# A change to a kernel

A Trainium2 kernel in raw Bass. Each change is traced through the code before it is run; then its result is given, and at the end why.

## The inputs

From the reference program:

~~~python
kernel_name = 'mk_xattn_ffn_d1_seqx_r4_38bf6c'
~~~

The reference program's inputs, by name, type and shape:

~~~text
x: float32 [4, 1024, 256]
ctx_1024: float32 [4, 154, 256]
L0_xattn_Wq: float32 [256, 256]
L0_xattn_Wk: float32 [256, 256]
L0_xattn_Wv: float32 [256, 256]
L0_xattn_Wp: float32 [256, 256]
L0_xattn_bp: float32 [256]
L0_xattn_ln_g: float32 [16]
L0_xattn_ln_b: float32 [16]
L0_ffn_W_gate_router: float32 [256, 8]
L0_ffn_expert_bias: float32 [8]
L0_ffn_Wg: float32 [8, 256, 192]
L0_ffn_Wu: float32 [8, 256, 192]
L0_ffn_Wd: float32 [8, 192, 256]
L0_ffn_Wg_s: float32 [256, 192]
L0_ffn_Wu_s: float32 [256, 192]
L0_ffn_Wd_s: float32 [192, 256]
~~~

## The kernel

This version passes the check below. Parts that the changes do not touch are left out, as marked.

~~~python
from contextlib import ExitStack
import concourse.bass as bass
from concourse import mybir
from concourse.bass import ds
import numpy as np
F32 = mybir.dt.float32
F16 = mybir.dt.float16
I32 = mybir.dt.int32
ALU = mybir.AluOpType
ACT = mybir.ActivationFunctionType
AX = mybir.AxisListType.X
P = 128
B, N, D = 4, 1024, 256
M, H, HD = 154, 16, 16
KC = D // P
GH = 4
G = H // GH
GW = GH * HD
KT = B + 1
R_ = M - P
CH = GH + 1
TT = 2
QH = 512
NB = B * N // QH
UNITS = NB * G
PIECES = B * N // (TT * P)
EARLY = 3
LATE = PIECES - 2
TILES = B * N // P
E, F = 8, 192
FC = 2
FP = F // FC
SLOTS = 2 * TILES + E
ROW = D + 4
SCALE = 8.0 / HD
EPS = 1e-5
GUARD = 64.0
NOWHERE = B * N
SPARE = (SLOTS - 2 * TILES) * P
QUADS = TILES // 4
PARTS = 4
PT = TILES // PARTS
PP = PIECES // PARTS
REGION = B * N + P
NOROW = E * REGION
ROWS = NOROW + SPARE
BIG = 1e30
BASE = 16
def quads(eng, tiles, body):
    body(0)
    with eng.Fori(1, tiles // 4 - 1) as a:
        body(a)
    body(tiles // 4 - 1)
def more(a, tiles):
    return not (isinstance(a, int) and a == tiles // 4 - 1)
def build(nc, x, xT, ctxT, wq, wkv, wp, bp, ln_g, ln_b, centre, ident, ident16, own, wr, wgu, wd, wgu_s, wd_s, e_bias, tri_c, rev_c, reg_c, tok_c, tst_c, fill_c,
          gate_c, x2_cols, sorted_rows, out):
    ctx = ExitStack()
    with ctx:
        def sb(name, shape, dt=F32):
            return ctx.enter_context(nc.sbuf_tensor(name, shape, dt))
        def ps(name, shape, dt=F32):
            return ctx.enter_context(nc.psum_tensor(name, shape, dt))
        def sem(name):
            return ctx.enter_context(nc.semaphore(name))
        def views(memory, *shapes):
            at, out_ = 0, []
            for shape in shapes:
                n_ = int(np.prod(shape))
                v_ = memory[:, at:at + n_]
                if len(shape) == 2:
                    v_ = v_.rearrange("p (a b) -> p a b", a=shape[0])
                if len(shape) == 3:
                    v_ = v_.rearrange("p (a b c) -> p a b c", a=shape[0], b=shape[1])
                out_.append(v_)
                at += n_
            return out_
# ... lines 78 to 89 left out
        XR = sb("XR", [P, TILES, ROW])
        LGT = sb("LGT", [P, PP // 2, P])
# ... lines 92 to 95 left out
        VS = sb("VS", [P, B, H, 2 * HD])
        VR = sb("VR", [P, B, G, GW])
        ON = sb("ON", [P, 2, 2 * HD])
        OR_ = sb("OR", [P, GH, HD])
# ... lines 100 to 103 left out
        OTT = sb("OTT", [P, 3, QH])
        rec = sb("rec", [P, 2, QH])
        xstat = sb("xstat", [P, EARLY * TT, 6])
        xmv = sb("xmv", [P, EARLY * TT, 2])
        qeps = sb("qeps", [P, EARLY * TT])
        route = sb("route", [P, 2 * P + 3 * E + TILES + 9 * PT * E + 8 * PT + 3 * E + 4 * PT + 2 * TILES])
        qss = sb("qss", [P, 2, TT * H])
        qln = sb("qln", [P, 2, TT * H])
        qr = sb("qr", [P, 2, TT * H])
        nq = sb("nq", [P, TT, G, GH, HD])
        qs = sb("qs", [P, TT, G, GH, 2, HD], F16)
        ostat = sb("ostat", [P, TT, 6])
        omv = sb("omv", [P, TT, 2])
        oln = sb("oln", [P, TT])
        orr = sb("orr", [P, TT])
        late_mv = sb("late_mv", [P, PIECES - LATE, TT, 2])
        late_r = sb("late_r", [P, PIECES - LATE, TT])
        pmem = attn[:, 0:2 * CH * QH]
        Pb = pmem.rearrange("p (a c n) -> p a c n", a=2, c=CH)
        qT = attn[:, 2 * CH * QH:].bitcast(F16).rearrange("p (a g n) -> p a g n", a=3, g=G)
        k_words = 2 * G * KT * P // 2
        KT_ = scores_in[:, 0:k_words].bitcast(F16).rearrange("p (l g n) -> p l g n", l=2, g=G)
        KR = scores_in[:, k_words:].bitcast(F16).rearrange("p (l g b n) -> p l g b n", l=2, g=G, b=B)
# ... lines 127 to 145 left out
        x_col, act_g, h_in, h_col = views(scores_in[:, :], (4, D), (4, F), (2, F), (4, D))
        x_row, y_out = views(VS[:, :, :, :].rearrange("p b h d -> p (b h d)"), (4, ROW), (4, D)) if False else (
            views(VS[:, :, :, :].rearrange("p b h d -> p (b h d)"), (4, ROW))[0], VR[:, :, :, :].rearrange("p b g d -> p (b g) d").rearrange(
                "p (k q) d -> p k (q d)", k=4))
# ... lines 150 to 156 left out
        v_in = sem("v_in")
        x_early = [sem(f"x_early{n}") for n in range(EARLY)]
        wq_in = sem("wq_in")
        g_in = sem("g_in")
# ... lines 161 to 182 left out
        kt_act = sem("kt_act")
        kr_set = sem("kr_set")
        gu_in = sem("gu_in")
        gu_ln = sem("gu_ln")
        gu_rt = sem("gu_rt")
        k_u = sem("k_u")
        u_all = sem("u_all")
        guarded = sem("guarded")
        b_rem = sem("b_rem")
        pre = sem("pre")
        u_ready = sem("u_ready")
        sq_ready = sem("sq_ready")
        qv_ready = sem("qv_ready")
        qr_ready = sem("qr_ready")
        qs_ready = sem("qs_ready")
        qt_ready = sem("qt_ready")
        q_done = sem("q_done")
        q_hi = sem("q_hi")
        nq_ready = sem("nq_ready")
        act_q = sem("act_q")
        act_o = sem("act_o")
        s_ready = sem("s_ready")
        exp_done = sem("exp_done")
        pv_ready = sem("pv_ready")
        pv_norm = sem("pv_norm")
        d_log = sem("d_log")
        d_rec = sem("d_rec")
        bias_done = sem("bias_done")
        y_ready = sem("y_ready")
        ov_ready = sem("ov_ready")
        or_ready = sem("or_ready")
        o_done = sem("o_done")
        x2_ready = sem("x2_ready")
        x2t_ready = sem("x2t_ready")
        x2t_sb = sem("x2t_sb")
        lg_ready = sem("lg_ready")
        x2t_st = [sem("x2t_st0"), sem("x2t_st1")]
# ... lines 220 to 252 left out
        def gate_bank(k):
            return bankS[:, k % 2, :]
        def down_bank(k):
            return bankS[:, 2 + k % 2, 0:D]
        def row_bank(h):
            return (bankV[:, :], bankD[:, :])[h]
        late = range(LATE, PIECES)
        late_bank = [bankV[:, :], bankD[:, :]]
        block = ctx.enter_context(nc.Block())
        def aside(eng):
            eng.sem_inc(aside_n[eng.engine], 1)
        squares = lambda n: X2T[:, n, :] if n < 2 else nq[:, :, :, :, :].rearrange("p t g j d -> p (t g j d)")
        q_bank = lambda n: bankR[:, :] if n == 1 else bankQ[:, :]
        halves = [(hl, g) for hl in range(2) for g in range(G)]
        turn_bank = [bankS[:, 3, :], bankV[:, :], bankD[:, :]]
# ... lines 268 to 272 left out
        def _(sp):
# ... lines 274 to 279 left out
            for dst, src in ((gb[:, 0, :], ln_g.partition_broadcast(P)), (gb[:, 1, :], ln_b.partition_broadcast(P)),
                             (own_sb[:], own), (id16[:], ident16)):
                sp.dma_start(dst, src).then_inc(g_in, 16)
            sp.dma_start(X1[:, 0:EARLY * TT, :], x_t[:, 0:EARLY * TT]).then_inc(x_rows[0], 16)
            for k in range(KC):
                sp.dma_start(c_x[:, k, KT * P:], ctxT[k * P:(k + 1) * P, KT * P:]).then_inc(v_in, 16)
            for dst, src in ((bp_sb[:], bp.partition_broadcast(P)), (id32[:], ident), (wp_sb[:], wp.rearrange("(k p) n -> p k n", p=P)),
                             (wr_sb[:], wr.rearrange("(k p) n -> p k n", p=P))):
                sp.dma_start(dst, src).then_inc(c_in, 16)
            for b, (t0, t1) in enumerate(((EARLY * TT, 16), (16, TILES))):
                sp.dma_start(X1[:, t0:t1, :], x_t[:, t0:t1]).then_inc(x_rows[b + 1], 16)
            for dst, src in ((tri, tri_c[0]), (ones, tri_c[1]), (ebias, e_bias.partition_broadcast(P)), (rev, rev_c), (region, reg_c), (carry, reg_c),
# ... lines 292 to 296 left out
            def store(m):
                sp.wait_ge(x2t_sb, m + 1)
                sp.dma_start(x2_cols[m], X2T[:, m % 2, :]).then_inc(x2t_st[m % 2], 16)
# ... lines 300 to 310 left out
            def load_shared(a):
                if a >= 2:
                    sp.wait_ge(s_gu, 3 * a - 3)
                for h in range(2):
                    if a < QUADS - 1:
                        sp.wait_ge(x2t_st[h], 16 * (a + 1))
                    sp.dma_start(xs_col[:, a % 2, 2 * h:2 * h + 2], x2_cols[2 * a + h].rearrange("p (t c) -> p t c", t=2)).then_inc(s_ld[a % 2], 16)
            out_t = out[0:B * N].rearrange("(t p) d -> p t d", p=P)
            def set_out(a):
                sp.wait_ge(s_yd, 2 * a + 2)
                sp.dma_start(out_t[:, 4 * a:4 * a + 4], X1[:, 4 * a:4 * a + 4]).then_inc(out_set, 16)
            def spare_rows(e):
                at = sp.value_load(spare_at[0:1, e:e + 1], min_val=0, max_val=NOROW - P)
                sp.dma_start(sorted_rows.rearrange("s p r -> (s p) r")[ds(at, P), :], fill_c[0]).then_inc(spare_in, 16)
# ... lines 325 to 349 left out
            def load_rows(a):
                for h in range(2):
                    if not isinstance(a, int) or a >= 1:
                        sp.wait_ge(f_xt["e"], 2 * a + (h - 1))
                        sp.wait_ge(e_dst, 2 * a + (h - 1))
                    aside(sp)
                    for k in (2 * h, 2 * h + 1):
                        at = sp.value_load(rowt[0:1, ds(4 * a + k, 1)], min_val=0, max_val=ROWS // P - 1)
                        sp.dma_start(x_row[:, k], sorted_rows[ds(at, 1), :, :].rearrange("o p r -> p (o r)")).then_inc(f_ld["e"][h], 16)
# ... lines 359 to 362 left out
        def _(pool):
            for n in range(EARLY):
                pool.dma_start(early_x[n], xT.rearrange("(k p) t -> p k t", p=P)[:, :, 256 * n:256 * (n + 1)]).then_inc(x_early[n], 16)
            def load(n):
                pool.wait_ge(u_ready, 1 if n == EARLY + 1 else n - 1)
                pool.dma_start(x_in[:, n % 2, :, :], xT.rearrange("(k p) t -> p k t", p=P)[:, :, 256 * n:256 * (n + 1)]).then_inc(x_ld[n % 2], 16)
            for a_ in range(2):
# ... lines 370 to 372 left out
            pool.memset(VS[:, :, :, :], 0.0).then_inc(v_zero, 1)
            load(EARLY + 1)
            load(EARLY)
            pool.wait_ge(k_norm, 1)
            pool.wait_ge(k_co, 1)
# ... lines 378 to 380 left out
            for a_ in range(2):
                pool.wait_ge(k_hl, a_ + 1)
                last = pool.tensor_tensor(khl[:, 1, :, :, a_, :], keys_h, khl[:, 0, :, :, a_, :], ALU.subtract)
            last.then_inc(k_hl, 2)
            pool.wait_ge(k_hl, 4)
# ... lines 386 to 404 left out
            def biased(m):
                pool.wait_ge(qv_ready, m + 1)
                pool.tensor_tensor(X1[:, TT * m:TT * m + TT], X1[:, TT * m:TT * m + TT],
                                   bp_sb[:, :].unsqueeze(1).to_broadcast([P, TT, D]), ALU.add).then_inc(bias_done, 1)
            pool.wait_ge(kr_set, GH)
            for b in range(3):
                pool.wait_ge(x_rows[b], 16)
            pool.wait_ge(c_in, 16 * 4)
            for i in range(4):
                at = SPARE // 4 * i
                pool.dma_start(out[B * N + at:B * N + at + SPARE // 4].rearrange("(a p) d -> a p d", p=P), fill_c[2 * i:2 * i + 2, :, 0:D]).then_inc(y_st[i], 16)
            n_scat = [0]
            def scatter(rows, index):
                pool.indirect_dma_start(sorted_rows.rearrange("s p r -> (s p) r"), bass.IndirectOffsetOnAxis(ap=index, axis=0), rows, None,
                                        bounds_check=ROWS - 1, oob_is_err=False).then_inc(scat[n_scat[0] % 4], 16)
                n_scat[0] += 1
            def landed():
                for s in scat:
                    pool.wait_ge(s, 16 * (n_scat[0] // 4))
            def scattered(c, j):
                t, k = PT * c + j // 2, j % 2
                scatter(XR[:, t, :], pos[:, k, t:t + 1])
            for m in range(PIECES):
                biased(m)
                n = m + EARLY + 1
                if m >= 1 and n < PIECES:
                    load(n)
                if m >= PIECES - 5 and m < PIECES - 1:
                    pool.wait_ge(placed, 1)
                    pool.wait_ge(x2_ready, PP)
                    for j in range(4 * (m - PIECES + 5), 4 * (m - PIECES + 6)):
                        pool.wait_ge(pv_ready, UNITS // 2 + 2 + j // 2)
                        scattered(0, j)
            pool.wait_ge(placed, 2)
            pool.wait_ge(x2_ready, 2 * PP)
            for j in range(2 * PT):
                pool.wait_ge(pv_ready, min(UNITS, UNITS - 4 + j // 3))
                scattered(1, j)
            pool.wait_ge(placed, 3)
            pool.wait_ge(x2_ready, 3 * PP)
            for j in range(2 * PT):
                if j % 4 == 0:
                    landed()
                scattered(2, j)
# ... lines 449 to 456 left out
            for k in range(4):
                pool.wait_ge(y_st[k], BASE)
            pool.wait_ge(routed, 1)
            for i in range(SLOTS):
                pool.wait_ge(f_yd["e"], i + 1)
                if i >= 3:
                    pool.wait_ge(y_st[(i - 3) % 4], BASE + 16 * ((i - 3) // 4 + 1))
                for k in range(min(i, 2)):
                    landed = pool.value_load(gate[0:1, k, i:i + 1], min_val=BASE, max_val=BASE + 4 * SLOTS)
                    pool.wait_ge(y_st[(i - 1 - k) % 4], landed)
                    aside(pool)
                pool.indirect_dma_start(out, bass.IndirectOffsetOnAxis(ap=dest[:, i:i + 1], axis=0), y_out[:, i % 4], None,
                                        bounds_check=B * N + SPARE - 1, oob_is_err=True, compute_op=ALU.add).then_inc(y_st[i % 4], 16)
        @block.scalar
        def _(act):
            act.preload_act_table_set("natural_log_exp_and_others")
            def square(n):
                act.wait_ge(u_ready, n + 1)
                if n >= 2:
                    act.wait_ge(qs_ready, n)
                act.activation(squares(n), q_bank(n), ACT.Square).then_inc(sq_ready, 1)
            def root(n):
                act.wait_ge(qv_ready, n + 1)
                if n >= 2:
                    act.wait_ge(qs_ready, n - 1)
                act.activation(qln[:, n % 2], qss[:, n % 2], ACT.Ln).then_inc(act_q, 1)
                act.wait_ge(act_q, n + 1)
                act.activation(qr[:, n % 2], qln[:, n % 2], ACT.Exp, scale=-0.5).then_inc(qr_ready, 1)
            def high(n):
                act.wait_ge(nq_ready, n + 1)
                if n >= 1:
                    act.wait_ge(qt_ready, n)
                act.activation(qs[:, :, :, :, 0, :].rearrange("p t g j d -> p (t g j) d"),
                               nq[:, :, :, :, :].rearrange("p t g j d -> p (t g j) d"), ACT.Copy).then_inc(q_hi, 1)
            def columns_out(n):
                act.wait_ge(qt_ready, n + 1)
                act.activation(qT[:, (n // 2) % 3, :, 256 * (n % 2):256 * (n % 2) + 256],
                               q_bank(n).bitcast(F16).rearrange("p (g t) -> p g t", g=G), ACT.Copy).then_inc(q_done, 1)
            def turned(i):
                hl, g = halves[i]
                act.wait_ge(kt_rd, i + 1)
                act.activation(KT_[:, hl, g, :], turn_bank[i % 3].bitcast(F16)[:, 0:KT * P], ACT.Copy).then_inc(kt_act, 1)
            def value_rows(b2):
                act.wait_ge(v_rd, b2 + 1)
                act.wait_ge(v_zero, 1)
                src = value_bank[b2 % 3].rearrange("p (b h a d) -> p b h a d", b=2, a=2, d=HD)
                dst = VS[:, 2 * b2:2 * b2 + 2].rearrange("p b (h a) d -> p b h a d", a=2)
                for a_ in range(2):
                    act.activation(dst[:, :, :, a_, a_ * HD:(a_ + 1) * HD], src[:, :, :, a_, :], ACT.Copy).then_inc(v_rows, 1)
# ... lines 506 to 522 left out
            act.activation(khat_f, ktmp_f, ACT.Square).then_inc(k_sq, 1)
            high(0)
            turned(1)
            turned(3)
            columns_out(0)
            high(1)
            square(2)
            columns_out(1)
# ... lines 531 to 536 left out
            turned(7)
            high(2)
            columns_out(2)
            def exps(u, chunks):
                n, g = divmod(u, G)
                b = n // 2
                if u == 0 and 0 in chunks:
                    act.wait_ge(guarded, 2)
                if u >= 2 and 0 in chunks:
                    act.wait_ge(pv_ready, u - 1)
                for c in chunks:
                    act.wait_ge(s_ready, 2 * u + (1 if c < GH else 2))
                    act.activation(Pb[:, u % 2, c, :], bankS[:, c % GH, :], ACT.Exp,
                                   bias=bias[:, b, GH * g + c:GH * g + c + 1] if c < GH else biasR[:, b, g:g + 1]).then_inc(exp_done, 1)
            def denominators(u):
                act.wait_ge(pv_ready, u + 2)
                if u >= 2:
                    act.wait_ge(pv_norm, u)
                act.activation(rec[:, 0], bankD[:, :], ACT.Ln).then_inc(d_log, 1)
                act.wait_ge(d_log, u // 2 + 1)
                act.activation(rec[:, 0], rec[:, 0], ACT.Exp, scale=-1.0).then_inc(d_rec, 1)
            def out_root(m):
                act.wait_ge(ov_ready, m + 1)
                act.activation(oln[:, :], omv[:, :, 1], ACT.Ln).then_inc(act_o, 1)
                act.wait_ge(act_o, m + 1)
                act.activation(orr[:, :], oln[:, :], ACT.Exp, scale=-0.5).then_inc(or_ready, 1)
            def out_columns(m):
                act.wait_ge(x2t_ready, m + 1)
                if m >= 2:
                    act.wait_ge(x2t_st[m % 2], 16 * (m // 2))
                act.activation(X2T[:, m % 2, :], bankR[:, :], ACT.Copy).then_inc(x2t_sb, 1)
            def logit_exps(c):
                if c >= 1:
                    act.wait_ge(r_tot, c)
                act.wait_ge(lt_ready, c + 1)
                rows = (bankR if c < PARTS - 1 else bankD)[:, 0:PT * 32].rearrange("p (t e) -> p t e", e=32)
                act.activation(ex, rows[:, :, 0:E], ACT.Exp, scale=-1.0).then_inc(r_exp, 1)
            for n in range(NB):
                for g in range(G):
                    u, pc = G * n + g, q_piece(n, g)
                    if g % 2 == 0:
                        m = 2 * n - 3 + g // 2
                        exps(u, (0, 1))
                        if m >= 0:
                            out_root(m)
                        exps(u, (2, 3))
                        if u >= 2:
                            denominators(u - 2)
                        exps(u, (4,))
                        if m >= 0:
                            out_columns(m)
                        c, step = divmod(m, PP)
                        if c >= 1 and step == 0:
                            logit_exps(c - 1)
                        if pc < PIECES:
                            square(pc)
                    else:
                        exps(u, (0,))
                        if pc < PIECES:
                            root(pc)
                            exps(u, (1,))
                            high(pc)
                        else:
                            exps(u, (1,))
                        exps(u, (2, 3, 4))
                        if pc < PIECES:
                            columns_out(pc)
            out_root(LATE - 1)
            denominators(UNITS - 2)
            out_columns(LATE - 1)
            for k, m in enumerate(late):
                act.wait_ge(l_ov, k + 1)
                act.activation(late_r[:, k], late_mv[:, k, :, 1], ACT.Ln).then_inc(l_ln, 1)
                act.wait_ge(l_ln, k + 1)
                act.activation(late_r[:, k], late_r[:, k], ACT.Exp, scale=-0.5).then_inc(l_or, 1)
            def columns(a):
                for h in range(2):
                    act.wait_ge(f_xt["e"], 2 * a + (h + 1))
                    act.activation(x_col[:, 2 * h:2 * h + 2], row_bank(h).rearrange("p (t c) -> p t c", t=2), ACT.Copy) \
                        .then_inc(f_xc["e"], 1)
            def ffn(kind, tiles):
                def gates(a):
                    for k in range(4):
                        act.wait_ge(f_gu[kind], 4 * a + (k + 1))
                        if not isinstance(a, int) or a >= 1:
                            act.wait_ge(f_h[kind], 4 * a + (k - 3))
                        act.activation(act_g[:, k], gate_bank(k)[:, 0:F], ACT.Silu).then_inc(f_si[kind], 1)
                    if more(a, tiles):
                        columns(a + 1)
                return gates
            def shared(a):
                act.wait_ge(s_gu, 3 * a + 1)
                if a >= 1:
                    act.wait_ge(s_h, 2 * a - 1)
                act.activation(gs0, bankS[:, 0, :], ACT.Silu).then_inc(s_si, 1)
                act.wait_ge(s_gu, 3 * a + 3)
                if a >= 1:
                    act.wait_ge(s_h, 2 * a)
                act.activation(gs1[0:P // 2], bankS[0:P // 2, 2, :], ACT.Silu).then_inc(s_si, 1)
# ... lines 636 to 647 left out
        def _(pe):
            def times_two(bank, width, columns, weights):
                for t in range(TT):
                    for k in range(KC):
                        last = pe.matmul(bank[:, t * width:(t + 1) * width], columns(t, k), weights[:, k, :], start=(k == 0), stop=(k == KC - 1))
                return last
            def turn_two(bank, rows):
                for t in range(TT):
                    for k in range(KC):
                        last = pe.transpose(bank[:, (t * KC + k) * P:(t * KC + k + 1) * P], rows[:, t, k * P:(k + 1) * P], id32[:, :])
                return last
            def values(b2):
                if b2 >= 3:
                    pe.wait_ge(v_rows, 2)
                for b in range(2):
                    for k in range(KC):
                        at = (2 * b2 + b + (1 if b2 >= 2 else 0)) * P
                        last = pe.matmul(value_bank[b2 % 3][:, b * D:(b + 1) * D], c_x[:, k, at:at + P],
                                         wkv_sb[:, k, D:2 * D], start=(k == 0), stop=(k == KC - 1))
                last.then_inc(v_rd, 1)
            def turned_keys(i):
                hl, g = halves[i]
                pe.wait_ge(k_hl, 2 * hl + 2)
                if i >= 3:
                    pe.wait_ge((kt_dve, kt_act)[(i - 3) % 2], (i - 3) // 2 + 1)
                for t in range(KT):
                    last = pe.transpose(turn_bank[i % 3].bitcast(F16)[:, t * P:(t + 1) * P],
                                        khl[:, hl, t, GH * g:GH * g + GH].rearrange("p h a d -> p (h a d)"), id16[:, :])
                last.then_inc(kt_rd, 1)
            def project(n):
                if n < EARLY:
                    pe.wait_ge(x_early[n], 16)
                    xs = early_x[n]
                else:
                    pe.wait_ge(x_ld[n % 2], 16 * ((n - EARLY) // 2 + 1))
                    xs = x_in[:, n % 2]
                if n >= 2:
                    pe.wait_ge(q_done, n if n >= EARLY else 1)
                times_two(q_bank(n), D, lambda t, k: xs[:, k, t * P:(t + 1) * P], wq_sb).then_inc(u_ready, 1)
            def turned_queries(n):
                pe.wait_ge(qs_ready, n + 1)
                for g in range(G):
                    for t in range(TT):
                        last = pe.transpose(q_bank(n).bitcast(F16)[:, g * 256 + t * P:g * 256 + (t + 1) * P],
                                            qs[:, t, g].rearrange("p j a d -> p (j a d)"), id16[:, :])
                last.then_inc(qt_ready, 1)
            pe.wait_ge(wq_in, 16 * 2)
            for mt in range(KC):
                for k in range(KC):
                    last = pe.matmul(bankQ[:, mt * D:(mt + 1) * D], cen[:, k, mt * P:(mt + 1) * P], wq_raw[:, k, :],
                                     start=(k == 0), stop=(k == KC - 1))
            last.then_inc(wq_c, 1)
            pe.wait_ge(kx_in, 16 * 2)
            pe.wait_ge(w_h, 1)
            for t in range(KT):
                for k in range(KC):
                    last = pe.matmul(key_bank[:, t * D:(t + 1) * D], c_x[:, k, t * P:(t + 1) * P], wkv_sb[:, k, 0:D],
                                     start=(k == 0), stop=(k == KC - 1))
            last.then_inc(k_rd, 1)
# ... lines 707 to 726 left out
            def scores(u):
# ... lines 728 to 732 left out
                if u == 0:
                    pe.wait_ge(kt_dve, 4)
                    pe.wait_ge(kt_act, 4)
                    pe.wait_ge(k_norm, 1)
                else:
                    pe.wait_ge(exp_done, CH * u)
                for hl in range(2):
# ... lines 740 to 743 left out
            def rest_scores(u):
                n, g = divmod(u, G)
                b = n // 2
                q = qT[:, n % 3, g, :]
                if u == 0:
                    pe.wait_ge(kr_set, GH)
                pe.wait_ge(exp_done, CH * u + 1)
                for hl in range(2):
                    last = pe.matmul(bankS[:, 0, :], KR[:, hl, g, b, :], q, start=(hl == 0), stop=(hl == 1))
                last.then_inc(s_ready, 1)
# ... lines 754 to 771 left out
            def out_project(m, bank):
                n = m // 2
                pe.wait_ge(pv_norm, G * n + G)
                return times_two(bank, D, lambda t, k: OTT[:, (2 * n + k) % 3, 256 * (m % 2) + t * P:256 * (m % 2) + (t + 1) * P], wp_sb)
            def logits(bank):
                for k in range(KC):
                    for j in range(2 * TT):
                        last = pe.matmul(bank[32 * j:32 * j + 32, 0:P], wr_sb[:, k, :], X2T[:, j // TT, ((j % TT) * KC + k) * P:((j % TT) * KC + k + 1) * P],
                                         start=(k == 0), stop=(k == KC - 1))
                return last
            def logit_rows(bank):
                for i in range(PP // 2):
                    last = pe.transpose(bank[:, i * P:(i + 1) * P], LGT[:, i, :], id32[:, :])
                last.then_inc(lt_ready, 1)
            def turned_out(m):
                pe.wait_ge(x2_ready, m + 1)
                turn_two(bankR, XR[:, TT * m:TT * m + TT]).then_inc(x2t_ready, 1)
            def counts(c, bank):
                if c == 0:
                    pe.wait_ge(r_in, 16 * 7)
                pe.wait_ge(r_tot, c + 1)
                pe.matmul(bank[:, TT * E:TT * E + E], tri, total, start=True, stop=True)
                pe.matmul(bank[:, TT * E + E:TT * E + 2 * E], ones, total, start=True, stop=True).then_inc(r_sum, 1)
            def routed_out(m):
                pe.wait_ge(x2t_sb, m + 1)
                c, step = divmod(m, PP)
                if m % 2 == 1:
                    logits(bankR).then_inc(lg_ready, 1)
                elif c >= 1 and step == 0:
                    pe.wait_ge(o_done, 2 * c)
                    logit_rows(bankR)
                elif c >= 1:
                    counts(c - 1, bankR)
            for n in range(NB):
                for g in range(G):
                    u, pc = G * n + g, q_piece(n, g)
                    scores(u)
                    if u >= 1:
                        weighted(u - 1)
                    rest_scores(u)
                    if g % 2 == 0:
                        m = 2 * n - 3 + g // 2
                        if m >= 0:
                            turned_out(m)
                        if pc < PIECES:
                            project(pc)
                        if m >= 0:
                            routed_out(m)
                    else:
                        m = 2 * n - 2 + g // 2
                        if m >= 0:
                            c, step = divmod(m - 1, PP)
                            if m % 2 == 0:
                                pe.wait_ge(o_done, m // 2)
                            else:
                                pe.wait_ge(x2t_sb, m)
                                if c >= 1 and step == 0:
                                    pe.wait_ge(r_exp, c)
                                if c >= 1 and step == 2:
                                    pe.wait_ge(r_based, c)
                            out_project(m, bankR).then_inc(y_ready, 1)
                        if pc < PIECES:
                            turned_queries(pc)
            weighted(UNITS - 1)
            turned_out(LATE - 1)
# ... lines 837 to 839 left out
            def expert(tile):
                return pe.value_load(etile[0:1, ds(tile, 1)], min_val=0, max_val=E - 1)
            def transposes(a, h):
                pe.wait_ge(f_ld["e"][h], 32 * a + 32)
                for t in range(2):
                    for k in range(KC):
                        last = pe.transpose(row_bank(h)[:, (t * KC + k) * P:(t * KC + k + 1) * P], x_row[:, 2 * h + t, k * P:(k + 1) * P], id32[:, :])
                last.then_inc(f_xt["e"], 1)
            def ffn(kind, tiles):
                def four(a):
                    def up(k, e_):
                        if k % 2 == 0:
                            pe.wait_ge(f_xc["e"], 2 * a + (k // 2 + 1))
                        for c in range(KC):
                            rhs = wgu_sb[:, c, ds(e_, 1), :].rearrange("p o f -> p (o f)")
                            last = pe.matmul(gate_bank(k)[:, 0:2 * F], x_col[:, k, c * P:(c + 1) * P], rhs, start=(c == 0), stop=(c == KC - 1))
                        last.then_inc(f_gu[kind], 1)
                    def turn(k):
                        pe.wait_ge(f_h[kind], 4 * a + (k + 1))
                        for c in range(FC):
                            last = pe.transpose((bankQ, bankR)[k % 2][0:FP, c * P:(c + 1) * P], h_in[:, k % 2, c * FP:(c + 1) * FP], id32[:, :])
                        last.then_inc(f_ht[kind], 1)
                    def down(k, e_):
                        pe.wait_ge(f_hc[kind], 4 * a + (k + 1))
                        if k >= 2 or not isinstance(a, int) or a >= 1:
                            pe.wait_ge(f_yd[kind], 4 * a + (k - 1))
                        for c in range(FC):
                            rhs = wd_sb[0:FP, c, ds(e_, 1), :].rearrange("p o d -> p (o d)")
                            last = pe.matmul(down_bank(k), h_col[0:FP, k, c * P:(c + 1) * P], rhs,
                                             start=(c == 0), stop=(c == FC - 1))
                        last.then_inc(f_y[kind], 1)
# ... lines 871 to 888 left out
            def shared_up(a, c):
                if c == 0:
                    pe.wait_ge(s_ld[a % 2], 32 * (a // 2) + 32)
                if a >= 1:
                    if c == 0:
                        pe.wait_ge(s_si, 2 * a - 1)
                    else:
                        pe.wait_ge(s_h, 2 * a - 2 + c)
                for k in range(KC):
                    last = pe.matmul(bankS[:, c, :], wgus_sb[:, k, c * P:(c + 1) * P], xs_col[:, a % 2, :, k * P:(k + 1) * P],
                                     start=(k == 0), stop=(k == KC - 1))
                last.then_inc(s_gu, 1)
# ... lines 901 to 913 left out
            def shared(a):
                shared_up(a, 0)
                shared_up(a, 1)
                if a >= 1:
                    shared_down(a - 1)
                shared_up(a, 2)
# ... lines 920 to 941 left out
        def _(dve):
            link_n = [0]
            def link(ins):
                link_n[0] += 1
                ins.then_inc(pre, 1)
                dve.wait_ge(pre, link_n[0])
# ... lines 948 to 952 left out
            for k in range(KC):
                last = dve.tensor_tensor(v[:, k], v[:, k], hmean[:, k, 0, :].unsqueeze(2).to_broadcast([P, H, HD]), ALU.subtract)
            last.then_inc(w_h, 1)
            dve.wait_ge(wq_c, 1)
# ... lines 957 to 959 left out
            for k in range(KC):
                last = dve.tensor_tensor(wq_sb[:, k, :].rearrange("p (h d) -> p h d", d=HD), v[:, k],
                                         hmean[:, k, 1, :].unsqueeze(2).to_broadcast([P, H, HD]), ALU.subtract)
            last.then_inc(w_h, 1)
            dve.wait_ge(g_in, 16 * 4)
# ... lines 965 to 971 left out
            def stats(t0, tiles):
                for t in range(tiles):
                    last = dve.bn_stats(xstat[:, t, :], X1[:, t0 + t, :])
                link(last)
                for t in range(tiles):
                    last = dve.bn_aggr(xmv[:, t, :], xstat[:, t, :])
                link(last)
                link(dve.tensor_scalar(qeps[:, 0:tiles], xmv[:, 0:tiles, 1], EPS, EPS, ALU.add, ALU.mult))
            def spreads(n, at):
                dve.wait_ge(sq_ready, n + 1)
                if n >= 2:
                    dve.wait_ge(qr_ready, n - 1)
                link(dve.tensor_reduce(qss[:, n % 2], squares(n).rearrange("p (h d) -> p h d", d=HD), AX, ALU.add))
                for t in range(TT):
                    last = dve.tensor_scalar(qss[:, n % 2, t * H:(t + 1) * H], qss[:, n % 2, t * H:(t + 1) * H], 1.0 / HD,
                                             qeps[:, at + t:at + t + 1], ALU.mult, ALU.add)
                last.then_inc(qv_ready, 1)
            def queries(n):
                dve.wait_ge(qr_ready, n + 1)
                if n >= 1:
                    dve.wait_ge(qs_ready, n)
                nq_h = nq[:, :, :, :, :].rearrange("p t g j d -> p (t g j) d")
                dve.tensor_tensor(nq_h, q_bank(n).rearrange("p (h d) -> p h d", d=HD),
                                  qr[:, n % 2].unsqueeze(2).to_broadcast([P, TT * H, HD]), ALU.mult).then_inc(nq_ready, 1)
                hi, lo = (qs[:, :, :, :, l, :].rearrange("p t g j d -> p (t g j) d") for l in range(2))
                dve.wait_ge(q_hi, n + 1)
                dve.tensor_tensor(lo, nq_h, hi, ALU.subtract).then_inc(qs_ready, 1)
            def turned(i):
                hl, g = halves[i]
                dve.wait_ge(kt_rd, i + 1)
                dve.tensor_copy(KT_[:, hl, g, :], turn_bank[i % 3].bitcast(F16)[:, 0:KT * P]).then_inc(kt_dve, 1)
            def value_rest(b2):
                dve.wait_ge(v_rd, b2 + 3)
                for b in range(2):
                    dve.tensor_tensor(VR[:, 2 * b2 + b].rearrange("p g (j d) -> p g j d", d=HD),
                                      value_bank[(b2 + 2) % 3][:, b * D:(b + 1) * D].rearrange("p (g j d) -> p g j d", g=G, d=HD),
                                      own_sb[:, :].unsqueeze(1).unsqueeze(3).to_broadcast([P, G, GH, HD]), ALU.mult).then_inc(v_rest, 1)
            dve.wait_ge(k_sq, 1)
            link(dve.tensor_reduce(kss, ktmp, AX, ALU.add))
            dve.tensor_scalar(kss, kss, 1.0 / HD, EPS, ALU.mult, ALU.add).then_inc(k_ss, 1)
            dve.wait_ge(x_rows[0], 16)
            stats(0, EARLY * TT)
            dve.wait_ge(k_r, 1)
            dve.tensor_tensor(khat, key_bank.rearrange("p (r d) -> p r d", d=HD), kr.unsqueeze(2).to_broadcast([P, KT * H, HD]), ALU.mult) \
                .then_inc(k_norm, 1)
# ... lines 1017 to 1052 left out
            def norm(u):
                n, g = divmod(u, G)
                if u // 2 >= 3:
                    dve.wait_ge(y_ready, 2 * ((u // 2 - 3) // 2) + 2)
                dve.wait_ge(pv_ready, u + 2)
                dve.wait_ge(d_rec, u // 2 + 1)
                link(dve.tensor_tensor(rec[:, 1], bankD[:, :], rec[:, 0], ALU.mult))
                link(dve.scalar_tensor_tensor(out=rec[:, 1], in0=rec[:, 1], scalar=-2.0, in1=rec[:, 0], op0=ALU.add, op1=ALU.mult))
                for at in (0, GW):
                    dve.scalar_tensor_tensor(out=OTT[at:at + GW, (u // 2) % 3, :], in0=bankV[at:at + GW, :], scalar=-1.0,
                                             in1=rec[GW - at:2 * GW - at, 1], op0=ALU.mult, op1=ALU.mult).then_inc(pv_norm, 1)
            def added(m):
                dve.wait_ge(y_ready, m + 1)
                dve.wait_ge(bias_done, m + 1)
                xr = X1[:, TT * m:TT * m + TT]
                link(dve.tensor_tensor(xr, xr, bankR[:, :].rearrange("p (t d) -> p t d", t=TT), ALU.add))
                for t in range(TT):
                    last = dve.bn_stats(ostat[:, t, :], X1[:, TT * m + t])
                link(last)
                for t in range(TT):
                    last = dve.bn_aggr(omv[:, t, :], ostat[:, t, :])
                link(last)
                dve.tensor_scalar(omv[:, :, 1], omv[:, :, 1], EPS, None, ALU.add).then_inc(ov_ready, 1)
            def out_rows(m):
                dve.wait_ge(or_ready, m + 1)
                if m == 0:
                    dve.wait_ge(v_rows, 4)
                for t in range(TT):
                    last = dve.tensor_scalar(XR[:, TT * m + t, 0:D], X1[:, TT * m + t], omv[:, t, 0:1], orr[:, t:t + 1], ALU.subtract, ALU.mult)
                last.then_inc(x2_ready, 1)
            def out_logits(m):
                dve.wait_ge(lg_ready, m // 2 + 1)
                dve.tensor_copy(LGT[:, (m // 2) % 2, :], bankR[:, 0:P]).then_inc(o_done, 1)
            tile_of = lambda a: a.unsqueeze(2).to_broadcast([P, PT, E])
            of_e = lambda a: a.unsqueeze(1).to_broadcast([P, PT, E])
            def scored(c):
                if c == 0:
                    dve.wait_ge(r_in, 16 * 7)
                dve.wait_ge(r_exp, c + 1)
                link(dve.tensor_scalar(ex, ex, 1.0, None, ALU.add))
                link(dve.reciprocal(sc, ex))
                link(dve.tensor_tensor(sbias, sc, of_e(ebias), ALU.add))
            def best(k):
                link(dve.tensor_reduce(small[:, 1], sbias, AX, ALU.max))
                link(dve.tensor_tensor(cand, sbias, tile_of(small[:, 1]), ALU.is_equal))
                link(dve.tensor_tensor(cand, cand, of_e(rev), ALU.mult))
                link(dve.tensor_reduce(small[:, 2 + k], cand, AX, ALU.max))
            def taken(k):
                oh = (oh1, oh2)[k]
                link(dve.tensor_tensor(oh, cand, tile_of(small[:, 2 + k]), ALU.is_equal))
                link(dve.tensor_tensor(cand, oh, sc, ALU.mult))
                link(dve.tensor_reduce(small[:, 4 + k], cand, AX, ALU.add))
                if k == 0:
                    link(dve.scalar_tensor_tensor(out=sbias, in0=oh, scalar=-BIG, in1=sbias, op0=ALU.mult, op1=ALU.add))
            def counted(c):
                link(dve.tensor_tensor(cum_a, oh1, oh2, ALU.add))
                a_, b_ = cum_a, cum_b
                for step_ in (1, 2, 4):
                    dve.tensor_copy(b_[:, 0:step_], a_[:, 0:step_])
                    link(dve.tensor_tensor(b_[:, step_:], a_[:, step_:], a_[:, 0:PT - step_], ALU.add))
                    a_, b_ = b_, a_
                if c >= 1:
                    dve.wait_ge(r_sum, c)
                dve.tensor_copy(total, a_[:, PT - 1, :]).then_inc(r_tot, 1)
            def weights():
                link(dve.tensor_tensor(slot, cum_b, oh1, ALU.subtract))
                link(dve.tensor_tensor(slot, slot, oh2, ALU.subtract))
                link(dve.tensor_tensor(small[:, 6], small[:, 4], small[:, 5], ALU.add))
                link(dve.tensor_scalar(small[:, 6], small[:, 6], 1e-20, None, ALU.add))
                link(dve.reciprocal(small[:, 7], small[:, 6]))
                link(dve.tensor_tensor(wts, small[:, 4:6], small[:, 7].unsqueeze(1).to_broadcast([P, 2, PT]), ALU.mult))
            def sums_of(c, bank):
                dve.wait_ge(r_sum, c + 1)
                link(dve.tensor_tensor(base, carry, bank[:, TT * E:TT * E + E], ALU.add))
                dve.tensor_tensor(carry, carry, bank[:, TT * E + E:TT * E + 2 * E], ALU.add).then_inc(r_based, 1)
            def places_of(c):
                dve.wait_ge(r_based, c + 1)
                link(dve.tensor_tensor(slot, slot, of_e(base), ALU.add))
                for k, oh in enumerate((oh1, oh2)):
                    link(dve.tensor_tensor(cand, slot, oh, ALU.mult))
                    link(dve.tensor_reduce(pos_f[:, k], cand, AX, ALU.add))
                link(dve.tensor_copy(pos[:, :, PT * c:PT * c + PT], pos_f))
                link(dve.tensor_copy(XR[:, PT * c:PT * c + PT, D], tokens[:, PT * c:PT * c + PT]))
                link(dve.tensor_copy(XR[:, PT * c:PT * c + PT, D + 2:D + 4].rearrange("p t k -> p k t"), wts))
                dve.tensor_scalar(XR[:, PT * c:PT * c + PT, D + 1], small[:, 2], -1.0, float(E), ALU.mult, ALU.add).then_inc(placed, 1)
            for n in range(NB):
                for g in range(G):
                    u, pc = G * n + g, q_piece(n, g)
                    if g % 2 == 0:
                        m = 2 * n - 3 + g // 2
                        if pc < PIECES:
                            stats(TT * pc, TT)
                        if m >= 0:
                            out_rows(m)
                        if u >= 2:
                            norm(u - 2)
                        if pc < PIECES:
                            spreads(pc, 0)
                        if m >= 0 and m % 2 == 1:
                            out_logits(m)
                        c, step = divmod(m - PP, PP)
                        if c >= 0 and step == 1:
                            taken(0)
                            best(1)
                        if c >= 0 and step == 2:
                            sums_of(c, bankR)
                            weights()
                    else:
                        m = 2 * n - 2 + g // 2
                        if pc < PIECES:
                            queries(pc)
                        if m >= 0:
                            added(m)
                        c, step = divmod(u // 2 - 7, PP)
                        if c >= 0 and step == 0:
                            scored(c)
                            best(0)
                        if c >= 0 and step == 1:
                            taken(1)
                            counted(c)
                        if c >= 0 and step == 2:
                            places_of(c)
            norm(UNITS - 2)
# ... lines 1176 to 1179 left out
            def moments(k, m):
                dve.wait_ge(l_y, k + 1)
                dve.wait_ge(bias_done, m + 1)
                xr = X1[:, TT * m:TT * m + TT]
                link(dve.tensor_tensor(xr, xr, late_bank[k].rearrange("p (t d) -> p t d", t=TT), ALU.add))
                for t in range(TT):
                    last = dve.bn_stats(ostat[:, t, :], X1[:, TT * m + t])
                link(last)
                for t in range(TT):
                    last = dve.bn_aggr(late_mv[:, k, t, :], ostat[:, t, :])
                link(last)
                dve.tensor_scalar(late_mv[:, k, :, 1], late_mv[:, k, :, 1], EPS, None, ALU.add).then_inc(l_ov, 1)
            def rows_of(k, m):
                dve.wait_ge(l_or, k + 1)
                for t in range(TT):
                    last = dve.tensor_scalar(XR[:, TT * m + t, 0:D], X1[:, TT * m + t], late_mv[:, k, t, 0:1], late_r[:, k, t:t + 1],
                                             ALU.subtract, ALU.mult)
                last.then_inc(l_x2, 1)
            for k, m in enumerate(late):
# ... lines 1199 to 1203 left out
            def spare_rows():
                dve.wait_ge(t_in, 16 * 2)
                link(dve.tensor_tensor(count[:, 0], carry, region, ALU.subtract))
                n_i = count[:, 1].bitcast(I32)
                link(dve.tensor_scalar(n_i, count[:, 0], float(P - 1), None, ALU.add))
                link(dve.tensor_scalar(n_i, n_i, 7, 7, ALU.arith_shift_right, ALU.logical_shift_left))
                link(dve.tensor_copy(padded, n_i))
                dve.tensor_copy(spare_at, carry).then_inc(spares, 1)
# ... lines 1212 to 1232 left out
            def places(a):
                for h in range(2):
# ... lines 1235 to 1243 left out
                    aside(dve)
                    dve.tensor_tensor(w_slot[:, ds(4 * a + 2 * h, 2)], sel[:, 1], sel[:, 2], ALU.subtract).then_inc(e_dst, 1)
            def ffn(kind, tiles):
                def four(a):
                    def inner(k):
                        dve.wait_ge(f_si[kind], 4 * a + (k + 1))
                        if k >= 2 or not isinstance(a, int) or a >= 1:
                            dve.wait_ge(f_ht[kind], 4 * a + (k - 1))
                        dve.tensor_tensor(h_in[:, k % 2], act_g[:, k], gate_bank(k)[:, F:2 * F], ALU.mult).then_inc(f_h[kind], 1)
                    def columns(k):
                        dve.wait_ge(f_ht[kind], 4 * a + (k + 1))
                        aside(dve)
                        dve.tensor_copy(h_col[0:FP, k], (bankQ, bankR)[k % 2][0:FP, 0:D]).then_inc(f_hc[kind], 1)
                    def result(k):
                        dve.wait_ge(f_y[kind], 4 * a + (k + 1))
                        if not isinstance(a, int) or a >= 1:
                            dve.wait_ge(y_st[k], BASE + 16 * a)
                        dve.wait_ge(e_dst, 2 * a + (k // 2 + 1))
                        aside(dve)
                        w_k = w_slot[:, ds(4 * a + k, 1)]
                        dve.tensor_tensor(y_out[:, k], down_bank(k), w_k.to_broadcast([P, D]), ALU.mult).then_inc(f_yd[kind], 1)
# ... lines 1265 to 1279 left out
            def shared_result(a):
                dve.wait_ge(s_y, a + 1)
                for r, bank in enumerate((bankS[:, 3, :], bankQ[:, :])):
                    xt = X1[:, 4 * a + 2 * r:4 * a + 2 * r + 2]
                    dve.tensor_tensor(xt, xt, bank.rearrange("p (t d) -> p t d", t=2), ALU.add).then_inc(s_yd, 1)
# ... lines 1285 to 1323 left out
_OUT = (B, N, D)
def kernel(**inputs):
# ... lines 1326 to 1334 left out
    a["ctxT"] = np.ascontiguousarray(np.concatenate([c[:, :, :P].reshape(D, B * P), rest.reshape(D, P), np.tile(rest, (1, 1, GH)).reshape(D, B * P)], axis=1))
# ... lines 1336 to 1356 left out
    a["rev_c"] = np.tile(np.arange(E, 0, -1, dtype=np.float32), (P, 1))
    a["reg_c"] = np.tile(np.arange(E, dtype=np.float32) * REGION, (P, 1))
    a["tok_c"] = (np.arange(TILES)[None, :] * P + row[:, None]).astype(np.float32)
    a["tst_c"] = np.tile(np.arange(SLOTS, dtype=np.float32) * P, (P, 1))
# ... lines 1361 to 1363 left out
    a["gate_c"] = np.tile(np.stack([BASE + 16 * ((i - 1) // 4), BASE + 16 * ((i - 2) // 4)]).astype(np.float32), (P, 1, 1))
    nc = _bacc.Bacc("TRN2", target_bir_lowering=False, num_devices=1)
    args = {n: nc.dram_tensor(f"in_{n}", v.shape, mybir.dt.from_np(v.dtype), kind="ExternalInput").ap() for n, v in a.items()}
    out = nc.dram_tensor("out", (B * N + SPARE, D), F32, kind="ExternalOutput").ap()
    scratch = {n: nc.dram_tensor(n, shape, F32, kind="Internal").ap() for n, shape in (
# ... lines 1369 to 1373 left out
~~~

## The check

Each version is built for the chip and then run in the instruction-level simulator with its race detector on. The run must end, and the outputs must be finite and agree with the reference within bounds. A version can fail by a data race, a semaphore race, a deadlock, NaN or inf, wrong values, a read of memory that it has not written, or a refusal by the build. The simulator fills memory that was never written with NaN and refuses most reads of bytes that still belong to an earlier tile.

## Change 1, to the kernel above

~~~diff
--- before.py
+++ after.py
@@ -198,6 +198,8 @@
         qt_ready = sem("qt_ready")
         q_done = sem("q_done")
         q_hi = sem("q_hi")
+        q_low = sem("q_low")
+        q_high = sem("q_high")
         nq_ready = sem("nq_ready")
         act_q = sem("act_q")
         act_o = sem("act_o")
@@ -424,8 +426,18 @@
             def scattered(c, j):
                 t, k = PT * c + j // 2, j % 2
                 scatter(XR[:, t, :], pos[:, k, t:t + 1])
+            def halves_of(n):
+                hi, lo = (qs[:, :, :, :, l, :].rearrange("p t g j d -> p (t g j) d") for l in range(2))
+                nq_h = nq[:, :, :, :, :].rearrange("p t g j d -> p (t g j) d")
+                pool.wait_ge(nq_ready, n + 1)
+                pool.wait_ge(qt_ready, n)
+                pool.tensor_copy(hi, nq_h).then_inc(q_high, 1)
+                pool.wait_ge(q_high, n + 1 - EARLY)
+                pool.tensor_tensor(lo, nq_h, hi, ALU.subtract).then_inc(q_low, 1)
             for m in range(PIECES):
                 biased(m)
+                if m >= EARLY:
+                    halves_of(m)
                 n = m + EARLY + 1
                 if m >= 1 and n < PIECES:
                     load(n)
@@ -472,13 +484,17 @@
             act.preload_act_table_set("natural_log_exp_and_others")
             def square(n):
                 act.wait_ge(u_ready, n + 1)
-                if n >= 2:
+                if n >= 2 and n <= EARLY:
                     act.wait_ge(qs_ready, n)
+                if n > EARLY:
+                    act.wait_ge(q_low, n - EARLY)
                 act.activation(squares(n), q_bank(n), ACT.Square).then_inc(sq_ready, 1)
             def root(n):
                 act.wait_ge(qv_ready, n + 1)
-                if n >= 2:
+                if n >= 2 and n - 1 <= EARLY:
                     act.wait_ge(qs_ready, n - 1)
+                if n - 1 > EARLY:
+                    act.wait_ge(q_low, n - 1 - EARLY)
                 act.activation(qln[:, n % 2], qss[:, n % 2], ACT.Ln).then_inc(act_q, 1)
                 act.wait_ge(act_q, n + 1)
                 act.activation(qr[:, n % 2], qln[:, n % 2], ACT.Exp, scale=-0.5).then_inc(qr_ready, 1)
@@ -595,7 +611,6 @@
                         if pc < PIECES:
                             root(pc)
                             exps(u, (1,))
-                            high(pc)
                         else:
                             exps(u, (1,))
                         exps(u, (2, 3, 4))
@@ -685,7 +700,10 @@
                     pe.wait_ge(q_done, n if n >= EARLY else 1)
                 times_two(q_bank(n), D, lambda t, k: xs[:, k, t * P:(t + 1) * P], wq_sb).then_inc(u_ready, 1)
             def turned_queries(n):
-                pe.wait_ge(qs_ready, n + 1)
+                if n < EARLY:
+                    pe.wait_ge(qs_ready, n + 1)
+                else:
+                    pe.wait_ge(q_low, n + 1 - EARLY)
                 for g in range(G):
                     for t in range(TT):
                         last = pe.transpose(q_bank(n).bitcast(F16)[:, g * 256 + t * P:g * 256 + (t + 1) * P],
@@ -988,14 +1006,17 @@
                 last.then_inc(qv_ready, 1)
             def queries(n):
                 dve.wait_ge(qr_ready, n + 1)
-                if n >= 1:
+                if n >= 1 and n <= EARLY:
                     dve.wait_ge(qs_ready, n)
+                if n > EARLY:
+                    dve.wait_ge(q_low, n - EARLY)
                 nq_h = nq[:, :, :, :, :].rearrange("p t g j d -> p (t g j) d")
                 dve.tensor_tensor(nq_h, q_bank(n).rearrange("p (h d) -> p h d", d=HD),
                                   qr[:, n % 2].unsqueeze(2).to_broadcast([P, TT * H, HD]), ALU.mult).then_inc(nq_ready, 1)
                 hi, lo = (qs[:, :, :, :, l, :].rearrange("p t g j d -> p (t g j) d") for l in range(2))
-                dve.wait_ge(q_hi, n + 1)
-                dve.tensor_tensor(lo, nq_h, hi, ALU.subtract).then_inc(qs_ready, 1)
+                if n < EARLY:
+                    dve.wait_ge(q_hi, n + 1)
+                    dve.tensor_tensor(lo, nq_h, hi, ALU.subtract).then_inc(qs_ready, 1)
             def turned(i):
                 hl, g = halves[i]
                 dve.wait_ge(kt_rd, i + 1)
~~~

### Trace

1. The diff, hunk by hunk.
 - Two semaphores are added, `q_low` and `q_high`.
 - Pool gains `halves_of(n)`: it reads `nq` and writes both halves of `qs`. It is called for m >= 3, between `biased(m)` and `load(n)`.
 - ACT `square` and `root` swap `qs_ready` for `q_low` on later pieces.
 - ACT drops `high(pc)` from the unit loop.
 - PE `turned_queries` waits on `q_low` from piece 3.
 - DVE `queries` waits on `q_low` for n > 3, and does the `lo` subtraction only for n < 3.

2. Constants. B*N = 4096, so PIECES = 4096/256 = 16 and EARLY = 3. NB = 8, G = 4, UNITS = 32, PP = 4. `q_piece` and the prologue calls are in left-out lines. The printed calls are `high(0..2)` and `columns_out(0..2)` before the unit loop, which fits pieces 0 to 2 being prologue work.

3. Legality of the new Pool instructions. `qs` (F16) and `nq` (F32) are both `sb` tensors, so Pool touches no PSUM. The copy rounds to F16 as the ACT copy did, and the subtraction has the form of the DVE one. The Trainium skill's GPSIMD engine reference gives core k its own 16 partitions and warns of stale reads between cores. Here `hi` is read back on its own partitions, with `pool.wait_ge(q_high, n + 1 - EARLY)` in between (1 for n = 3). That read is ordered.

4. Counts on `q_low`. `halves_of(3)` makes it 1, and `halves_of(n)` makes it n - 2.
 - `turned_queries(n)` wants n + 1 - 3 = n - 2, its own piece.
 - `queries(4)` wants 1 and `square(4)` wants 1, both meaning piece 3 is finished with `nq`.
 - `root(5)` wants 5 - 1 - 3 = 1, so piece 3 again, and piece 3 shares slot 1 of `qr` with piece 5.
 - At the changeover, `queries(3)` wants `qs_ready` 3, which pieces 0 to 2 reach. `square(3)` wants 3, `root(3)` 2 and `root(4)` 3, all reachable.
 - `q_hi` reaches 3 from the three prologue `high` calls, and its DVE waits stop at 3.
 No count is left stranded by the swap itself.

5. Overwrite of `qs` by Pool. `halves_of(n)` waits `qt_ready` n, so piece n-1 has been transposed. `nq_ready` n+1 orders its read of `nq` after the DVE product. For n = 3 these are 3 and 4. Buffer order is sound wherever the call is reached.

6. Is Pool free to reach the call in time? Pool runs its instructions in program order, and a blocked wait holds everything behind it. The loop is:
 - m = 0: `biased(0)`, no load.
 - m = 1: `biased(1)`, then `load(5)`, which waits `u_ready` 4.
 - m = 2: `biased(2)`, then n = 6, `load(6)`, which waits `u_ready` 5 through `pool.wait_ge(u_ready, 1 if n == EARLY + 1 else n - 1)`.
 - m = 3: `biased(3)`, then `halves_of(3)`, then `load(7)`, which waits 6.
 Before the change the only Pool work standing behind `load(6)` was the bias addition and further loads. Now the making of `qs` for piece 3 stands there too.

7. What `load(5)` needs. `u_ready` 4 means projects 0 to 3. `project(3)` waits `x_ld[1]` 16, filled by `load(EARLY)`, and `q_done` 3, supplied by `columns_out(0..2)` from early pieces. Those use `qs_ready` and ACT/DVE halves, independent of `halves_of`. This wait is met.

8. What `load(6)` needs. `u_ready` 5 takes a fifth `project`, that is `project(4)`. Its lines are `if n >= 2: pe.wait_ge(q_done, n if n >= EARLY else 1)`, so it waits `q_done` 4.
 - `q_done` is raised once per `columns_out`; the fourth is `columns_out(3)`, which waits `act.wait_ge(qt_ready, n + 1)`, so 4.
 - `qt_ready` is raised once per `turned_queries`; the fourth is `turned_queries(3)`.
 - `turned_queries(3)` takes the new branch: `pe.wait_ge(q_low, n + 1 - EARLY)`, so 1.
 - `q_low` 1 comes only from the last instruction of `halves_of(3)`.
 - `halves_of(3)` is at m = 3 on Pool, behind `load(6)` at m = 2.
 The cycle closes: Pool at `u_ready` 5, PE at `q_low` 1, with `u_ready` at 4.

9. Does the unseen `q_piece` break the cycle? It can alter when a piece is visited, but not the `q_done` 4 wait inside `project(4)`, nor the single producer of `q_low`. Could another piece supply the fourth `q_done`? That would need a fourth `turned_queries`, and every n >= 3 waits `q_low` of at least 1. The printed sites show no other increment of `u_ready`, `q_done`, `qt_ready` or `q_low`. The cycle does not depend on timing.

10. A middle trip shows the same shape: with m = 9, `load(13)` wants `u_ready` 12, hence `project(11)`, `q_done` 11, `turned_queries(10)`, `q_low` 8, hence `halves_of(10)`, which stands behind that load. In the last trips the scatter waits look tight. At m = 11 they want `pv_ready` up to 19. If pc runs as 3 + u//2, `weighted(18)` at u = 19 comes ahead of `turned_queries(12)`, so those waits would not add a cycle. They are never reached.

11. Before the stall, do any changed accesses race? Pieces 0 to 2 keep their old producers. For piece 3, `square`, `root` and the DVE product run under `qs_ready` waits that still count correctly, and Pool never writes `qs`. Nothing earlier shows a fault.

12. Weighing. The Pool-to-PE cycle is certain on every schedule and is met at piece 3, before any output is stored. ACT then stops in `columns_out(3)`, and PE stops in `turned_queries(3)`. The forecast is a deadlock: Pool in `load(6)` waiting for `u_ready` 5 while PE waits for `q_low` 1.

Verdict before the run: it deadlocks (chance of passing: 2 in 100).

### Result

The version deadlocked.

~~~text
DeadlockException: Deadlock detected!
simulate(): machine quiescent with 41 timeline(s) still parked — deadlock:
  core 0 I-3002: parked on SemWait { wait: SyncWait { sync_type: semaphore, id: 148, ant_name: Some("qt_ready"), wait_mode: sem_ge_imm, wait_value: Some(4), wait_reg: None }, receive_overhead_ns: 8 }
  core 0 I-3960: parked on SemWait { wait: SyncWait { sync_type: semaphore, id: 151, ant_name: Some("q_low"), wait_mode: sem_ge_imm, wait_value: Some(1), wait_reg: None }, receive_overhead_ns: 29 }
~~~

## Trying a fix

Step 8 found this cycle: `q_low` 1 is `turned_queries(3)` on PE, `qt_ready` 4 is `columns_out(3)` on ACT; Pool's `load(6)` is not among the two printed waits. Since `load(m + 4)` needs `halves_of(m + 1)`, the call moves one trip earlier throughout.

~~~diff
--- before.py
+++ after.py
@@ -437,6 +437,6 @@
             for m in range(PIECES):
                 biased(m)
-                if m >= EARLY:
-                    halves_of(m)
+                if m + 1 >= EARLY and m + 1 < PIECES:
+                    halves_of(m + 1)
                 n = m + EARLY + 1
                 if m >= 1 and n < PIECES:
~~~

Pieces 3 to 15 are each made once, before the load whose `u_ready` wait depends on them. `halves_of(3)` now needs only `project(3)`, fed by a load before the loop. Every count and buffer wait stays. With the likely piece order, scatter waits up to `pv_ready` 25 precede no half needed for them. The remaining risk is a left-out wait on `qs_ready` above 3, or a left-out user of `nq`. Chance of passing: 85 in 100.

The patched version passed the check.

The run confirms that moving the call one trip earlier cures the deadlock and exposes no second fault; the patched version was not run on a chip. The try rested in part on left-out lines: the piece order, a possible wait on `qs_ready` above 3 and a possible further user of `nq`. Only the passing run answers for those. In the patched order the scatters at m = 11 to 14 stand behind the next piece's halves. Two forecast phrases are false. "needs only `project(3)`": `halves_of(3)` waits for `nq_ready` 4, which also takes `square(3)` and `root(3)` on ACT and `spreads(3)` and the product in `queries(3)` on DVE. Its wait for `qt_ready` 3 adds nothing, since `project(3)` already waits for `q_done` 3. "before the load": pieces 13 to 15 have none after them.

## Why change 1 failed

The rule that decides the case is queue order: the PSUM page of the Trainium skill calls the GpSimd queue strict FIFO, so a later call cannot overtake a blocked wait.

In the first kernel the same load order was harmless, because ACT's `high(pc)` and DVE made both halves without Pool.

A chip would hang too (not run): the cycle lies in the semaphore waits, and the skill's hang guide lists an unsatisfiable set of waits as a cause of hangs.

The trace in hindsight. The forecast was right. Step 8 decided it.

Two side remarks are false. Step 6: "the only Pool work standing behind `load(6)` was the bias addition and further loads"; the `scattered` calls and the final indirect adds into `out` stood there too. Step 12: "before any output is stored"; four `pool.dma_start` calls into the spare rows of `out` come before the piece loop.

Step 10 leaned on the left-out `q_piece` and `weighted`. The patched run does not settle its remark about the scatter waits in change 1's order: there the scatters at m = 11 come before `halves_of(12)`, and in the patched version they come after it. The deadlock at piece 3 does not depend on that remark. The result bears out step 9, which held whatever `q_piece` says.

To carry over. When a producing step moves onto an in-order queue, trace each wait that stands ahead of it on that queue, a prefetch's wait included, back through the other engines, and check that it does not need the moved step.
